# A change to a kernel

A Trainium2 kernel in raw Bass. Each change is traced through the code before it is run; then its result is given, and at the end why.

## The inputs

From the reference program:

~~~python
kernel_name = 'mk_metaformer_d2_conv_nchw256_r2_dd0124'
~~~

The reference program's inputs, by name, type and shape:

~~~text
x: float32 [4, 128, 32, 32]
L0_conv_offset_w: float32 [27, 128, 3, 3]
L0_conv_offset_b: float32 [27]
L0_conv_dcn_w: float32 [128, 128, 3, 3]
L0_ffn_attention_mask: float32 [8, 1, 1, 2048]
L0_ffn_wr: float32 [128, 1]
L0_ffn_br: float32 [1]
L0_ffn_w1: float32 [128, 512]
L0_ffn_b1: float32 [512]
L0_ffn_w2: float32 [512, 128]
L0_ffn_b2: float32 [128]
L1_conv_weight: float32 [128, 128, 3, 3]
L1_ffn_W_gat: float32 [128, 16]
L1_ffn_att_src: float32 [4, 4]
L1_ffn_att_dst: float32 [4, 4]
L1_ffn_b_gat: float32 [16]
L1_ffn_ln_gamma: float32 [16]
L1_ffn_ln_beta: float32 [16]
L1_ffn_W1: float32 [4, 128, 256]
L1_ffn_b1: float32 [4, 256]
L1_ffn_W2: float32 [4, 256, 128]
L1_ffn_b2: float32 [4, 128]
L1_ffn_edge_index: int32 [2, 524288]
~~~

## The kernel

This version passes the check below. Parts that the changes do not touch are left out, as marked.

~~~python
from collections import namedtuple
from contextlib import ExitStack
import numpy as np
import concourse.bass as bass
from concourse import mybir
F32 = mybir.dt.float32
BF16 = mybir.dt.bfloat16
I32 = mybir.dt.int32
ALU = mybir.AluOpType
ACT = mybir.ActivationFunctionType
AX_X = mybir.AxisListType.X
P = 128
# ... lines 13 to 15 left out
NODES = IMGS * POS
CHUNK = 512
CHUNKS = NODES // CHUNK
# ... lines 19 to 23 left out
GROUP = 4
WIN = 8
# ... lines 26 to 40 left out
BATCH = 96
BCHUNKS = 64
KEPT2 = BCHUNKS * 8
ROUND = 16
# ... lines 45 to 50 stand in the diff
KEY_PART = 1024
# ... lines 52 to 55 left out
HEADS = 4
EXPERTS = 4
HE = HEADS * EXPERTS
ROW = HE + HEADS
PARTS = EXPERTS + 1
SUMS = (PARTS + 1) * HEADS
HIS = TILES
PIECE = 16
PIECES = KEPT1 // PIECE // IMGS
LayerNorm = namedtuple("LayerNorm", "eps turns mean_ready centred squared var_ready std_ready inv_ready spread normed")
def metaformer_kernel(nc, a, out):
    with ExitStack() as ctx:
        def sb(name, shape, dt=F32):
            return ctx.enter_context(nc.sbuf_tensor(name, shape, dt))
        def sem(name):
            return ctx.enter_context(nc.semaphore(name))
        banks = ctx.enter_context(nc.psum_tensor("banks", [P, 8, CHUNK], F32))
        ps = [banks[:, i, :] for i in range(8)]
        bank_of = lambda i, p=slice(0, P): banks[p, bass.ds(i, 1), :].rearrange("p o c -> p (o c)")
        X = sb("X", [P, CHUNKS, CHUNK])
        T = sb("T", [P, CHUNKS, CHUNK])
# ... lines 77 to 81 left out
        sq = sb("sq", [P, 2, CHUNK])
        shared_buf = sb("shared", [P, 4096])
# ... lines 84 to 87 left out
        ident = sb("ident", [P, P])
        mean_w = sb("mean_w", [P, P])
        eps = sb("eps", [P, 2])
        k_bias = sb("k_bias", [P, 4])
# ... lines 92 to 97 stand in the diff
        taps_w = sb("taps_w", [P, 2 * TAPS * P])
        w_dcn = taps_w[:, 0:TAPS * P]
        shared = shared_buf
# ... lines 101 to 112 left out
        small = sb("small", [P, 3072])
# ... lines 114 to 142 left out
        generic = sb("generic", [P, MAX_BATCHES * BATCH])
        offs = scratch[:, 2 * ECOLS:2 * ECOLS + TILES * 32].rearrange("p (t k) -> p t k", k=32)
        off_rows = sq[0:32, :, :]
        def hat_space(t):
            hats, rest = (t[:, o:o + SRC_T * TAPS * WIN].rearrange("p (a r) -> p a r", r=WIN) for o in (0, 576))
            xs, x_rest = (t[:, o:o + SRC_T * TAPS].rearrange("p (t k) -> p t k", k=TAPS) for o in (1152, 1224))
            cols = [t[:, o:o + 1024].bitcast(BF16).rearrange("p (t k) -> p t k", k=2 * P) for o in (1296, 2320)]
# ... lines 150 to 157 left out
        round_k = sb("round_k", [P, ROUND])
        neg_lo = sb("neg_lo", [P, 1])
# ... lines 160 to 167 stand in the diff
        hi_b = sb("hi_b", [P, KEPT1], BF16)
        left_i = sb("left_i", [P, 2, 8], I32)
# ... lines 170 to 177 left out
        table_d = nc.dram_tensor("table_d", (NODES, ROW), F32, kind="Internal").ap()
        w_gat = sb("w_gat", [P, HE])
        att = sb("att", [P, 2, HE])
        gat_v = sb("gat_v", [P, 3, HE])
        table = shared[:, 2048:2688].rearrange("p (t f) -> p t f", f=ROW)
        prod = shared[:, 2688:3200].rearrange("p (t f) -> p t f", f=HE)
        table_d_dst = nc.dram_tensor("table_d_dst", (NODES, HEADS), F32, kind="Internal").ap()
        a_dst = sb("a_dst", [P, HIS, HEADS])
        bucket_dst = sb("bucket_dst", [P, HIS, HEADS])
        last_row = sb("last_row", [P, ROW])
        s_max = sb("s_max", [P, HIS, HEADS])
        m_run = sb("m_run", [P, HIS, HEADS])
# ... lines 190 to 202 stand in the diff
        m_pad = sq[:, :, :].rearrange("p a b -> p (a b)")[:, 0:HEADS * P + 1]
        m_scan = m_pad[:, 1:HEADS * P + 1]
# ... lines 205 to 212 stand in the diff
        node_run = scratch[:, 2 * NODES:2 * NODES + HIS * PARTS * HEADS].rearrange("p (t j h) -> p t j h", j=PARTS, h=HEADS)
        node_w = vals2[:, :, :, :].rearrange("p a k f -> p (a k f)")[:, 0:2 * HIS * HEADS].rearrange("p (a t h) -> p a t h", a=2, h=HEADS)
        agg_2 = shared[:, 3200:3200 + HIS * HE].rearrange("p (t f) -> p t f", f=HE)
# ... lines 216 to 226 stand in the diff
                 TEN[:, 0:2, :, :].rearrange("p a b c -> p (a b c)"), TEN[:, 2:4, :, :].rearrange("p a b c -> p (a b c)")]
        y_exp = [y.rearrange("p (i c) -> p i c", c=CHUNK) for y in y_exp]
        def image(t):
            return t[:, :, :].rearrange("p (n h) c -> p n (h c)", n=IMGS)
        x_in, wa_in, wb_in = sem("x_in"), sem("wa_in"), sem("wb_in")
        made = sem("made")
        padded = sem("padded")
        turned_stds = sem("turned_stds")
# ... lines 235 to 238 left out
        hats_ready, rows_turned, rows_done, sel_made, far_sel, reps_made = (sem(n) for n in (
# ... lines 240 to 252 left out
        passed = sem("passed")
# ... lines 254 to 257 left out
        batches_known, batch_ready, turned, turned_out, batch_known = (sem(n) for n in (
            "batches_known", "batch_ready", "turned", "turned_out", "batch_known"))
        batch_in, generic_made, generic_out = sem("batch_in"), sem("generic_made"), sem("generic_out")
        round_ready, round_stored, rounds_known = sem("round_ready"), sem("round_stored"), sem("rounds_known")
        r2_chain, summed_last = sem("r2_chain"), sem("summed_last")
        r_chain, rb_chain, b_chain = sem("r_chain"), sem("rb_chain"), sem("b_chain")
        feat_ready, t_chain, table_ready, table_out, last_in = (sem(n) for n in (
            "feat_ready", "t_chain", "table_ready", "table_out", "last_in"))
# ... lines 266 to 279 stand in the diff
            yield f, (k, h)
# ... lines 281 to 293 left out
        def _(sp):
# ... lines 295 to 341 left out
            ways = sp.value_load(num[0:1, N_WAYS:N_WAYS + 1], min_val=1, max_val=WAYS)
            rest = sp.value_load(num[0:1, N_REST:N_REST + 1], min_val=0, max_val=MAX_ROUNDS // WAYS - 1)
            def load_slots(first, count, landed):
                with sp.Fori(0, count) as r:
                    sp.dma_start(slot_k[:, bass.ds(r * ROUND, ROUND)],
                                 rounds_d[bass.ds(first + r, 1)].rearrange("o p s -> (o p) s")).then_inc(key1_in, 16)
                sp.wait_ge(key1_in, landed)
                sp.sem_inc(keys_there, 1)
            load_slots(0, ways, ways * 16)
            sp.wait_ge(cv_ready, CHUNKS)
# ... lines 352 to 363 stand in the diff
                    sp.wait_ge(ends_ready, k + 1)
                    sp.sem_inc(passed, 1)
                    load_slots(k * WAYS + WAYS, WAYS, k * (WAYS * 16) + 2 * WAYS * 16)
                sp.nop()
            for n in range(IMGS):
                sp.wait_ge(res4, 2 * n + 2)
                sp.dma_start(out[n].rearrange("c h w -> c (h w)"), image(X)[:, n, :]).then_inc(stored, 16)
            sp.wait_ge(stored, 16 * IMGS)
        @block.gpsimd
        def _(pool):
# ... lines 374 to 382 left out
            nc.gpsimd.affine_select(out=ident[:, :], in_=ident[:, :], compare_op=ALU.not_equal, fill=1.0, base=0,
                                    pattern=[[-1, P]], channel_multiplier=1).then_inc(made, 1)
# ... lines 385 to 404 left out
            nc.gpsimd.affine_select(out=below[:, :, :], in_=below[:, :, :], compare_op=ALU.is_gt, fill=0.0, base=0,
                                    pattern=[[1, EXPERTS], [-1, EXPERTS]], channel_multiplier=0).then_inc(made2, 1)
# ... lines 407 to 413 left out
            def select_rows(taps, at, width, step, first, signal, done):
                rows = sel[:, at:at + width, :].rearrange("p a b -> p (a b)").rearrange("p (k w c) -> p k w c", k=taps, w=WIN if step > 0 else 1)
                for s in range(3):
                    nc.gpsimd.affine_select(out=rows, in_=rows, compare_op=ALU.not_equal, fill=1.0, base=-first - WIN * s,
                                            pattern=[[-3 * WIN, taps], [-step, rows.shape[2]], [0, rows.shape[3]]],
                                            channel_multiplier=1).then_inc(signal, 1)
                    pool.wait_ge(signal, done + s + 1)
            nc.gpsimd.memset(sel[:, :, :], 0.0).then_inc(sel_made, 1)
            pool.wait_ge(sel_made, 1)
# ... lines 423 to 425 left out
            for s in range(3):
# ... lines 427 to 432 stand in the diff
            pool.wait_ge(rows_turned, 4 * IMGS)
            nc.gpsimd.memset(generic[:, :], 0.0).then_inc(made2, 1)
            pool.wait_ge(counted, 1)
            nc.gpsimd.partition_all_reduce(counts_max[:, :], counts[:, :], P, bass.bass_isa.ReduceOp.max).then_inc(reduced, 1)
            pool.wait_ge(counted, 2)
            nc.gpsimd.partition_all_reduce(counts_max[:, :], counts[:, :], P, bass.bass_isa.ReduceOp.max).then_inc(reduced, 1)
# ... lines 439 to 467 left out
            for n in range(IMGS):
                for h in range(2):
                    i = 2 * n + h
                    pool.wait_ge(ln2.normed, i + 3)
                    nc.gpsimd.tensor_copy(XP[:, n, 1 + HROWS * h:1 + HROWS * (h + 1), 1:1 + SIDE],
                                          T[:, i, :].rearrange("p (r c) -> p r c", c=SIDE)).then_inc(padded, 1)
            batches = pool.value_load(num[0:1, N_BATCH:N_BATCH + 1], min_val=1, max_val=MAX_BATCHES)
            with pool.Fori(0, batches) as b:
                for k in range(2):
                    pool.wait_ge(counted, 2 * b + 3 + k)
# ... lines 478 to 484 stand in the diff
                for half in range(2):
                    pool.wait_ge(idx1_ready, asked + half + 1)
# ... lines 487 to 514 stand in the diff
                nc.scalar.activation(warm[:, 0:1], eps[:, ln.eps:ln.eps + 1], ACT.Sqrt)
                def square(i):
# ... lines 517 to 519 left out
                    nc.scalar.activation(squares[:, i % 6, :], T[:, i, :], ACT.Square).then_inc(ln.squared, 1)
# ... lines 521 to 531 left out
            def key_tests(q):
                cols = bass.ts(q, KEY_PART)
# ... lines 534 to 633 left out
            with act.Fori(0, IMGS) as n:
                for h in range(2):
                    i = 2 * n + h
                    for c in range(HID):
                        act.wait_ge(h_ready, HID * i + c + 1)
                        nc.scalar.activation(hid[h][:, c, :], ps[4 + c % 2][:, :], ACT.Gelu_apprx_tanh,
                                             bias=f_b1[:, c:c + 1]).then_inc(gelu_done, 1)
# ... lines 641 to 647 left out
            with act.Fori(0, batches) as b:
                act.wait_ge(batch_ready, b + 1)
                for q in range(BATCH // 4):
                    act.wait_ge(turned, b * (BATCH // 4) + q + 2)
                    nc.scalar.activation(routed[:, q * CHUNK:(q + 1) * CHUNK], ps[4 + q % 2][:, :], ACT.Relu,
                                         bias=neg_lo[:, :]).then_inc(turned_out, 1)
# ... lines 654 to 657 left out
            act.sem_inc(my_done, 2)
            def hidden(i, e):
                v = EXPERTS * i + e
                act.wait_ge(my_ready, v + 1)
                for c in range(2):
                    act.wait_ge(mid_ready, 2 * v + c + 1)
                    nc.scalar.activation(mid[:, e % 2, c, :], ps[2 + c][:, :], ACT.Gelu, bias=m_b1[:, e, c:c + 1]).then_inc(mid_done, 1)
# ... lines 665 to 671 stand in the diff
# ... lines 672 to 675 left out
            def slot_sums(R):
                for k, t in enumerate((v_den, decay)):
                    act.wait_ge(e_ask, R * 3 + k + 1)
# ... lines 679 to 686 left out
            nc.scalar.activation(node_w, node_w, ACT.Exp).then_inc(f_exp, 1)
# ... lines 688 to 692 left out
            i = CHUNKS - 1
            hidden(i, 0)
# ... lines 695 to 701 stand in the diff
            act.wait_ge(f_ask, 3)
# ... lines 703 to 708 stand in the diff
                dve.sem_inc(ln.centred, 2)
                for i in range(CHUNKS):
# ... lines 711 to 713 left out
                    nc.vector.tensor_tensor(T[:, i, :], X[:, i, :], ps[i % 2][:, :], ALU.subtract).then_inc(ln.centred, 1)
# ... lines 715 to 726 left out
            def chained(s_, first=0, apart=False):
                n = [0]
                def run(ins):
                    n[0] += 1
                    ins.then_inc(s_, 1)
                    dve.wait_ge(s_, first + n[0])
                    if apart:
                        dve.sem_inc(passed, 1)
                return run, n
# ... lines 736 to 1004 left out
            with dve.Fori(0, IMGS) as n:
# ... lines 1006 to 1028 left out
                for h in range(2):
                    i = 2 * n + h
                    dve.wait_ge(fin_a, i + 1)
# ... lines 1032 to 1038 stand in the diff
                dve.sem_inc(batch_ready, 1)
                for c in range(BATCH // 16):
                    dve.wait_ge(turned_out, b * (BATCH // 4) + 4 * (c + 1) + 2)
                    dve.sem_inc(passed, 1)
# ... lines 1043 to 1055 left out
                dve.sem_inc(passed, 1)
                before = dve.value_load(num[0:1, N_ALL:N_ALL + 1], min_val=0, max_val=MAX_ROUNDS)
                dve.wait_ge(round_stored, before * 16 + 16)
# ... lines 1059 to 1064 stand in the diff
                with dve.If(full > 0):
# ... lines 1066 to 1076 left out
                dve.sem_inc(passed, 1)
# ... lines 1078 to 1080 left out
                whole, more = num[:, N_UA:N_UB + 1], num[:, N_MORE:N_MORE + 1]
                run(nc.vector.tensor_scalar(whole, e_ab, float(WAYS - 1), None, ALU.add))
                run(nc.vector.tensor_scalar(whole, whole, 3, None, ALU.logical_shift_right))
                run(nc.vector.tensor_tensor(more, num[:, N_UA:N_UA + 1], num[:, N_UB:N_UB + 1], ALU.add))
# ... lines 1085 to 1090 stand in the diff
                run(nc.vector.tensor_copy(num[:, N_BASE:N_BASE + 1], num[:, N_ALL:N_ALL + 1]))
                run(nc.vector.tensor_tensor(num[:, N_ALL:N_ALL + 1], num[:, N_ALL:N_ALL + 1], num[:, N_EA:N_EA + 1], ALU.add))
# ... lines 1093 to 1097 left out
                def emit(at, part, place=None):
                    step, _ = chained(r2_chain, at * 5, True)
# ... lines 1100 to 1115 left out
                    dve.nop()
# ... lines 1117 to 1122 stand in the diff
            nc.vector.memset(m_pad[:, 0:1], 0.0)
# ... lines 1124 to 1130 left out
            with dve.Fori(0, IMGS) as n:
                for h in range(2):
                    i = 2 * n + h
# ... lines 1134 to 1148 stand in the diff
                step(nc.vector.tensor_copy(his, slot_int))
                step(nc.vector.tensor_tensor(diff[:, 1:P], his[:, 1:P], his[:, 0:P - 1], ALU.not_equal))
                step(nc.vector.tensor_scalar(ends[:, P - 1:P], his[:, P - 1:P], 1.0, None, ALU.add))
                step(nc.vector.scalar_tensor_tensor(ends[:, 0:P - 1], his[:, 0:P - 1], 1.0, diff[:, 1:P], ALU.add, ALU.mult))
# ... lines 1153 to 1184 stand in the diff
                step(nc.vector.scalar_tensor_tensor(z_all, z_all, 0.2, z_all, ALU.mult, ALU.max))
# ... lines 1186 to 1203 left out
            def slot_merge(R):
# ... lines 1205 to 1217 left out
                dve.wait_ge(e_exp, R * 3 + 3)
                dve.sem_inc(passed, 1)
                step(nc.vector.tensor_tensor(node_run, node_run, grown(0), ALU.mult))
# ... lines 1221 to 1230 stand in the diff
            for k, o in ((0, table[:, :, HE:ROW]), (1, a_dst[:, :, :])):
# ... lines 1232 to 1237 stand in the diff
            run(nc.vector.scalar_tensor_tensor(cand[:, :, :], cand[:, :, :], 0.2, cand[:, :, :], ALU.mult, ALU.max))
# ... lines 1239 to 1242 left out
            run(nc.vector.tensor_tensor(s_max[:, :, :], s_max[:, :, :], pen[:, :].unsqueeze(2).to_broadcast([P, HIS, HEADS]), ALU.add))
            run(nc.vector.tensor_tensor(m_run[:, :, :], cand[:, :, :], s_max[:, :, :], ALU.max))
# ... lines 1245 to 1257 stand in the diff
            dve.wait_ge(f_exp, 1)
            run(nc.vector.tensor_tensor(node_w[:, 1, :, :], node_w[:, 1, :, :], to_last[:, :].unsqueeze(2).to_broadcast([P, HIS, HEADS]), ALU.mult))
# ... lines 1260 to 1263 left out
            run(nc.vector.tensor_tensor(node_run[:, :, 1:PARTS, :], node_run[:, :, 1:PARTS, :], by_expert(prod[:, :, :]), ALU.add))
# ... lines 1265 to 1273 stand in the diff
            agg = agg_2
# ... lines 1275 to 1278 left out
            row = lambda k: gat_v[:, k:k + 1, :].to_broadcast([P, HIS, HE])
# ... lines 1280 to 1298 stand in the diff
            run(nc.vector.tensor_tensor(square(0), other, mine, ALU.is_gt))
# ... lines 1300 to 1307 left out
            dve.wait_ge(f_exp, 3)
            run(nc.vector.scalar_tensor_tensor(gate[:, :, :], cand[:, :, :], 1.5, gate[:, :, :], ALU.is_lt, ALU.mult))
            run(nc.vector.tensor_reduce(stat[:, 3, :], gate[:, :, :], AX_X, ALU.add))
# ... lines 1311 to 1331 stand in the diff
                return nc.tensor.matmul(o, l, r, start=start, stop=stop, **kw)
            def norm(ln, res, credit):
                def mean(i):
# ... lines 1335 to 1338 left out
                    mm(ps[i % 2][:, :], mean_w[:, :], X[:, i, :], True, True).then_inc(ln.mean_ready, 1)
# ... lines 1340 to 1593 left out
            def hidden(i, e):
                v = EXPERTS * i + e
                for c in range(2):
                    pe.wait_ge(mid_done, 2 * v + c + 1)
                    mm(ps[2 + c][:, :], m_w1[:, e, c * P:(c + 1) * P], T[:, i, :], True, True).then_inc(mid_ready, 1)
            def expert_out(i, e):
# ... lines 1600 to 1607 stand in the diff
# ... lines 1608 to 1611 left out
            def turn_ends(R):
                pe.wait_ge(ends_ready, R + 1)
                nc.tensor.transpose(ps[7][:, 0:P], ends, ident[:, :]).then_inc(ends_turned, 1)
# ... lines 1615 to 1636 left out
            with pe.If(rest > 0):
                with pe.Fori(0, rest) as k:
                    turn_ends(k + 1)
                    pe.wait_ge(oh_ready, k + 2)
                    pe.sem_inc(passed, 1)
                    slot_sums(k + 1)
# ... lines 1643 to 1656 stand in the diff
    "f_w1": ("L0_ffn_w1", (P, HID * P)), "f_b1": ("L0_ffn_b1", (P, HID)),
    "edges": ("L1_ffn_edge_index", (2, EDGES)), "w_gat": ("L1_ffn_W_gat", (P, HE)),
# ... lines 1659 to 1665 stand in the diff
# ... lines 1666 to 1675 left out
    for name, (source, shape) in _WEIGHTS.items():
# ... lines 1677 to 1679 left out
        elif name == "f_b1":
            w = w.reshape(HID, P).T
# ... lines 1682 to 1688 stand in the diff
# ... lines 1689 to 1692 left out
~~~

## The check

Each version is built for the chip and then run in the instruction-level simulator with its race detector on. The run must end, and the outputs must be finite and agree with the reference within bounds. A version can fail by a data race, a semaphore race, a deadlock, NaN or inf, wrong values, a read of memory that it has not written, or a refusal by the build. The simulator fills memory that was never written with NaN and refuses most reads of bytes that still belong to an earlier tile.

## Change 1, to the kernel above

~~~diff
--- before.py
+++ after.py
@@ -45,6 +45,9 @@
 HALFR = ROUND // 2
 MAX_BATCHES = -(-ECOLS // BATCH)
 WAYS = P // ROUND
+STEP = 8
+HALF_STEP = STEP // 2
+STEPS = P // STEP
 MAX_ROUNDS = ECOLS * P // ROUND
 LAST = NODES - 1
 NONE = -8192.0
@@ -92,6 +95,7 @@
         ones_b = sb("ones_b", [P, P], BF16)
         later = sb("later", [P, P])
         rows_g = sb("rows_g", [P, 2, HALFR, ROW])
+        rows_step = rows_g[:, 0, :, :].rearrange("p (a k) f -> p a k f", a=2)
         vals2 = sb("vals2", [P, 2, HALFR, ROW])
         w_off = rows_g[:, :, :, :].rearrange("p a k f -> p (a k f)")[:, 0:TAPS * 32].rearrange("p (k c) -> p k c", c=32)
         b_off = sb("b_off", [32, 1])
@@ -160,8 +164,8 @@
         counts = sb("counts", [P, 2])
         rest_n = sb("rest_n", [P, BATCH * P // ECOLS])
         counts_max = sb("counts_max", [P, 2])
-        num = sb("num", [P, 14], I32)
-        N_LEFT, N_A, N_B, N_BATCH, N_EA, N_EB, N_BASE, N_ALL, N_FAR, N_WAYS, N_REST, N_UA, N_UB, N_MORE = range(14)
+        num = sb("num", [P, 15], I32)
+        N_LEFT, N_A, N_B, N_BATCH, N_EA, N_EB, N_BASE, N_ALL, N_FAR, N_WAYS, N_REST, N_UA, N_UB, N_MORE, N_STEPS = range(15)
         lane = sb("lane", [P, P])
         lane_b = sb("lane_b", [P, P], BF16)
         lo_b = sb("lo_b", [P, KEPT1], BF16)
@@ -190,13 +194,13 @@
         pen = sb("pen", [P, HIS])
         cand = sb("cand", [P, HIS, HEADS])
         g_idx = sb("g_idx", [P, ROUND], I32)
-        per_hi = sb("per_hi", [P, HEADS, HIS])
         slot_f = sel[:, :, :].rearrange("p a b -> p (a b)").bitcast(F32)
         reset = slot_f[:, 0:HEADS * P]
         diff, ends, his = (slot_f[:, o:o + P] for o in (512, 640, 768))
-        slot_idx = slot_f[:, 896:896 + P + ROUND].bitcast(I32)
+        slot_idx = slot_f[:, 896:896 + P + STEP].bitcast(I32)
         slot_int = slot_f[:, 1040:1040 + P].bitcast(I32)
         slot_k = slot_f[:, 1168:1168 + P]
+        slot_lo = slot_f[:, 1296:1296 + P].bitcast(I32)
         z_all = kept2[:, :]
         z_by_head = z_all.rearrange("p (h s) -> p h s", h=HEADS)
         feat_s = taps_w[:, 0:HE * P].rearrange("p (f s) -> p f s", f=HE)
@@ -205,8 +209,8 @@
         decay = f_w1[:, :]
         v_den = f_w2[:, :, :].rearrange("p c d -> p (c d)")
         v_agg = shared[:, 0:HE * P]
-        oh_slots = shared[:, 3200:3200 + ROUND * HIS].rearrange("p (k t) -> p k t", t=HIS)
-        pick_grid = shared[:, 0:ROUND * HEADS * HIS].rearrange("p (k h t) -> p k h t", h=HEADS, t=HIS)
+        oh_slots = shared[:, 3200:3200 + STEP * HIS].rearrange("p (k t) -> p k t", t=HIS)
+        pick_grid = shared[:, 0:STEP * HEADS * HIS].rearrange("p (k h t) -> p k h t", h=HEADS, t=HIS)
         sums_t = small[:, :].rearrange("p (n f) -> p n f", f=SUMS)
         oh_ends = generic[:, 0:P * HIS].rearrange("p (n t) -> p n t", t=HIS)
         node_new = shared[:, 3200:3200 + HIS * SUMS].rearrange("p (t f) -> p t f", f=SUMS)
@@ -216,11 +220,17 @@
         m_w1 = pads[:, 2048:3072].rearrange("p (e h) -> p e h", e=EXPERTS)
         m_b1 = sb("m_b1", [P, EXPERTS, 2])
         m_w2 = pads[:, 3072:4096].rearrange("p (e k d) -> p e k d", e=EXPERTS, k=2)
-        m_b2 = sb("m_b2", [P, EXPERTS])
+        m_b2 = sb("m_b2", [P, P])
         below = sb("below", [P, EXPERTS, EXPERTS])
         stat = sb("stat", [P, 4, HIS])
         score = sb("score", [P, HIS, EXPERTS])
         gate = sb("gate", [P, HIS, EXPERTS])
+        own_tiles = sb("own_tiles", [P, HIS])
+        gat_g = sb("gat_g", [P, HE])
+        gat_b = sb("gat_b", [P, EXPERTS])
+        gate_t = sq[:, 0, 0:P]
+        gate_rows = [generic[:, o:o + CHUNK].rearrange("p (j n) -> p j n", n=P) for o in (0, CHUNK)]
+        gate_diag = [t[:, 0:2048].rearrange("p (j e n) -> p j e n", e=EXPERTS, n=P) for t in (shared, small)]
         pair = shared[:, 0:1024].rearrange("p (a t f) -> p a t f", a=2, t=HIS)
         mid = pads[:, 0:4 * CHUNK].rearrange("p (a b c) -> p a b c", a=2, b=2)
         y_exp = [scratch[:, 0:NODES], scratch[:, NODES:2 * NODES],
@@ -266,14 +276,15 @@
         key1_in, idx1_ready, rows1_in, max1_done, m1_chain = (sem(n) for n in (
             "key1_in", "idx1_ready", "rows1_in", "max1_done", "m1_chain"))
         rows_landed = [[rows1_in, sem("rows1_b")], [sem("rows2_in"), sem("rows2_b")]]
-        adst_ready, adst_out, adst_in, keys_there = (sem(n) for n in ("adst_ready", "adst_out", "adst_in", "keys_there"))
+        adst_ready, adst_in, keys_there = (sem(n) for n in ("adst_ready", "adst_in", "keys_there"))
         ends_ready, ends_turned, oh_ready, k_chain, s_chain = (sem(n) for n in (
             "ends_ready", "ends_turned", "oh_ready", "k_chain", "s_chain"))
         e_ask, e_exp, scanned, sums_turned, sums_kept, summed = (sem(n) for n in (
             "e_ask", "e_exp", "scanned", "sums_turned", "sums_kept", "summed"))
         f_exp, f_ask = sem("f_exp"), sem("f_ask")
         mid_ready, mid_done, my_ready, my_done = sem("mid_ready"), sem("mid_done"), sem("my_ready"), sem("my_done")
-        gates_known, gates_ready, gated, gated_b, res4 = (sem(n) for n in ("gates_known", "gates_ready", "gated", "gated_b", "res4"))
+        gates_known, rows_gated, diag_dve, diag_act, gated, res4 = (sem(n) for n in (
+            "gates_known", "rows_gated", "diag_dve", "diag_act", "gated", "res4"))
         def unit_fills(s):
             k, h = (s // 2 + 1) % TAPS, s % 2
             f = 2 * k + k // 3 + h + (1 if k % 3 else 0)
@@ -352,12 +363,12 @@
             sp.dma_start(m_w1[:, :, :], a["m_w1"].rearrange("e c h -> c e h")).then_inc(wd_in, 16)
             sp.dma_start(m_w2[:, :, :, :], a["m_w2"].rearrange("e (k p) d -> p e k d", p=P)).then_inc(wd_in, 16)
             sp.wait_ge(table_ready, 1)
-            sp.dma_start(table_d.rearrange("(t p) f -> p t f", p=P), table[:, :, :]).then_inc(table_out, 16)
+            sp.dma_start(table_d.rearrange("(p t) f -> p t f", p=P), table[:, :, :]).then_inc(table_out, 16)
             sp.wait_ge(adst_ready, 1)
-            sp.dma_start(table_d_dst.rearrange("(t p) h -> p t h", p=P), a_dst[:, :, :]).then_inc(adst_out, 16)
+            sp.dma_start(table_d_dst.rearrange("(t p) h -> p t h", p=P), a_dst[:, :, :]).then_inc(adst_in, 16)
             sp.wait_ge(table_out, 16)
             sp.dma_start(last_row[:, :], table_d[LAST].partition_broadcast(P)).then_inc(last_in, 16)
-            sp.wait_ge(adst_out, 16)
+            sp.wait_ge(adst_in, 16)
             sp.dma_start(bucket_dst[:, :, :], table_d_dst.rearrange("(p t) h -> p t h", t=HIS)).then_inc(adst_in, 16)
             with sp.If(rest > 0):
                 with sp.Fori(0, rest) as k:
@@ -427,6 +438,11 @@
                 nc.gpsimd.affine_select(out=x_rows, in_=x_rows, compare_op=ALU.not_equal, fill=1.0, base=-X_AT - s,
                                         pattern=[[-3, TAPS], [0, P]], channel_multiplier=1).then_inc(sel_made, 1)
                 pool.wait_ge(sel_made, 8 + s)
+            nc.gpsimd.memset(own_tiles[:, :], 1.0).then_inc(sel_made, 1)
+            for base, step in ((0, -EXPERTS), (EXPERTS - 1, EXPERTS)):
+                pool.wait_ge(sel_made, 11 if base == 0 else 12)
+                nc.gpsimd.affine_select(out=own_tiles[:, :], in_=own_tiles[:, :], compare_op=ALU.is_ge, fill=0.0, base=base,
+                                        pattern=[[step, HIS]], channel_multiplier=1 if base == 0 else -1).then_inc(sel_made, 1)
             pool.wait_ge(off_ready, CHUNKS)
             nc.gpsimd.tensor_copy(lane_pair, lane_b[:, :].unsqueeze(2).to_broadcast([P, P, 2])).then_inc(reps_made, 1)
             pool.wait_ge(hats_ready, IMGS + 1)
@@ -478,7 +494,7 @@
                     pool.sem_inc(passed, 1)
                     nc.gpsimd.partition_all_reduce(counts_max[:, :], counts[:, :], P, bass.bass_isa.ReduceOp.max).then_inc(reduced, 1)
             pool.wait_ge(rounds_known, 1)
-            ways = pool.value_load(num[0:1, N_WAYS:N_WAYS + 1], min_val=1, max_val=WAYS)
+            steps = pool.value_load(num[0:1, N_STEPS:N_STEPS + 1], min_val=1, max_val=STEPS)
             rest = pool.value_load(num[0:1, N_REST:N_REST + 1], min_val=0, max_val=MAX_ROUNDS // WAYS - 1)
             pool.wait_ge(table_out, 16)
             def gather(asked, free):
@@ -487,28 +503,25 @@
                     pool.sem_inc(passed, 1)
                     pool.wait_ge(max1_done, free + half + 1)
                     pool.sem_inc(passed, 1)
-                    for k in range(HALFR):
-                        c = half * HALFR + k
-                        pool.indirect_dma_start(rows_g[:, half, k, :], None, table_d,
-                                                bass.IndirectOffsetOnAxis(ap=g_idx[:, c:c + 1], axis=0)).then_inc(rows_landed[half][k // GROUP], 16)
-            with pool.Fori(0, ways) as r:
+                    for k in range(HALF_STEP):
+                        c = half * HALF_STEP + k
+                        pool.indirect_dma_start(rows_step[:, half, k, :], None, table_d,
+                                                bass.IndirectOffsetOnAxis(ap=g_idx[:, c:c + 1], axis=0)).then_inc(rows_landed[half][k // 2], 16)
+            with pool.Fori(0, steps) as r:
                 gather(2 * r, 2 * r)
             with pool.If(rest > 0):
                 with pool.Fori(0, rest) as k:
-                    with pool.Fori(0, WAYS) as r:
-                        gather(k * (2 * WAYS + 2) + (2 * WAYS + 2) + 2 * r, k * (2 * WAYS) + 2 * WAYS + 2 * r)
+                    with pool.Fori(0, STEPS) as r:
+                        gather(k * (2 * STEPS + 2) + (2 * STEPS + 2) + 2 * r, k * (2 * STEPS) + 2 * STEPS + 2 * r)
                     pool.nop()
                 pool.nop()
-            with pool.Fori(0, CHUNKS) as i:
-                pool.wait_ge(gated, EXPERTS * (i + 1) + 2)
-                pool.sem_inc(passed, 1)
-                for e in (0, 2):
-                    nc.gpsimd.tensor_tensor(y_exp[e][:, bass.ds(i, 1), :], y_exp[e][:, bass.ds(i, 1), :],
-                                            y_exp[e + 1][:, bass.ds(i, 1), :], ALU.add).then_inc(gated_b, 1)
-                pool.wait_ge(gated_b, 3 * i + 2)
-                pool.sem_inc(passed, 1)
-                nc.gpsimd.tensor_tensor(y_exp[0][:, bass.ds(i, 1), :], y_exp[0][:, bass.ds(i, 1), :],
-                                        y_exp[2][:, bass.ds(i, 1), :], ALU.add).then_inc(gated_b, 1)
+            pool.wait_ge(gates_known, 3)
+            pool.wait_ge(sel_made, 13)
+            for i in range(CHUNKS):
+                if i >= 2:
+                    pool.wait_ge(gated, i - 1)
+                nc.gpsimd.tensor_tensor(gate_rows[i % 2], gate_t.unsqueeze(1).to_broadcast([P, CHUNK // P, P]),
+                                        own_tiles[:, 4 * i:4 * i + 4].unsqueeze(2).to_broadcast([P, CHUNK // P, P]), ALU.mult).then_inc(rows_gated, 1)
         @block.scalar
         def _(act):
             def norm(ln, between=None):
@@ -665,7 +678,7 @@
             def expert_out(i, e):
                 v = EXPERTS * i + e
                 act.wait_ge(my_ready, v + 3)
-                nc.scalar.activation(y_exp[e][:, i, :], ps[4 + e % 2][:, :], ACT.Identity, bias=m_b2[:, e:e + 1]).then_inc(my_done, 1)
+                nc.scalar.copy(y_exp[e][:, i, :], ps[4 + e % 2][:, :]).then_inc(my_done, 1)
             with act.Fori(0, CHUNKS - 1) as i:
                 hidden(i, 0)
                 for e in range(1, EXPERTS):
@@ -695,7 +708,7 @@
             hidden(i, 1)
             expert_out(i, 0)
             act.wait_ge(f_ask, 2)
-            nc.scalar.activation(stat[:, 1, :], stat[:, 1, :], ACT.Sqrt, bias=eps[:, 1:2]).then_inc(f_exp, 1)
+            nc.scalar.activation(stat[:, 1, :], stat[:, 1, :], ACT.Sqrt, bias=eps[:, 1:2], scale=1.0 / HE).then_inc(f_exp, 1)
             hidden(i, 2)
             expert_out(i, 1)
             hidden(i, 3)
@@ -703,6 +716,14 @@
             nc.scalar.activation(gate[:, :, :], gate[:, :, :], ACT.Exp).then_inc(f_exp, 1)
             expert_out(i, 2)
             expert_out(i, 3)
+            act.wait_ge(gates_known, 2)
+            nc.scalar.copy(gate_t, ps[0][:, 0:P]).then_inc(gates_known, 1)
+            for i in range(CHUNKS):
+                if i >= 2:
+                    act.wait_ge(gated, i - 1)
+                for e in range(EXPERTS):
+                    last = nc.scalar.activation(gate_diag[i % 2][:, 3, e, :], ident[:, :], ACT.Copy, scale=gate[:, 4 * i + 3, e:e + 1])
+                last.then_inc(diag_act, 1)
         @block.vector
         def _(dve):
             def norm(ln, res, credit, between=(None, None)):
@@ -1032,7 +1053,7 @@
                     dve.wait_ge(fin_b, i + 1)
                     nc.vector.tensor_tensor(X[:, i, :], X[:, i, :], YF[:, i, :], ALU.add).then_inc(res2, 1)
             norm(ln2, res2, 0)
-            BATCH_STEPS = 30
+            BATCH_STEPS = 33
             dve.sem_inc(round_stored, 16)
             with dve.Fori(0, batches) as b:
                 run, n = chained(b_chain, b * BATCH_STEPS, True)
@@ -1059,6 +1080,9 @@
                 dve.sem_inc(passed, 1)
                 e_ab = num[:, N_EA:N_EB + 1]
                 run(nc.vector.tensor_scalar(e_ab, counts_max[:, :], float(ROUND - 1), None, ALU.add))
+                steps_ = num[:, N_STEPS:N_STEPS + 1]
+                run(nc.vector.tensor_scalar(steps_, counts_max[:, 0:1], float(STEP - 1), None, ALU.add))
+                run(nc.vector.tensor_scalar(steps_, steps_, 3, None, ALU.logical_shift_right))
                 run(nc.vector.tensor_scalar(e_ab, e_ab, 4, None, ALU.logical_shift_right))
                 run(nc.vector.memset(counts[:, 1:2], 0.0))
                 full = dve.value_load(num[0:1, N_EB:N_EB + 1], min_val=0, max_val=(1 << 17) // ROUND)
@@ -1085,6 +1109,7 @@
                 run(nc.vector.tensor_tensor(more, more, num[:, N_BATCH:N_BATCH + 1], ALU.add))
                 nc.vector.tensor_scalar(whole, whole, float(WAYS), None, ALU.mult)
                 run(nc.vector.tensor_scalar(more, more, -2.0, 1.0, ALU.add, ALU.min))
+                run(nc.vector.scalar_tensor_tensor(steps_, more, float(STEPS), steps_, ALU.mult, ALU.max))
                 run(nc.vector.tensor_tensor(num[:, N_UA:N_UA + 1], num[:, N_UA:N_UA + 1], more, ALU.mult))
                 run(nc.vector.tensor_tensor(num[:, N_EA:N_EA + 1], num[:, N_EA:N_EA + 1], num[:, N_UA:N_UA + 1], ALU.max))
                 run(nc.vector.tensor_copy(num[:, N_EB:N_EB + 1], num[:, N_UB:N_UB + 1]))
@@ -1117,6 +1142,7 @@
                 assert n[0] == BATCH_STEPS
                 dve.nop()
             run, _ = chained(t_chain)
+            run(nc.vector.tensor_scalar(num[:, N_STEPS:N_STEPS + 1], num[:, N_STEPS:N_STEPS + 1], 1.0, float(STEPS), ALU.max, ALU.min))
             nc.vector.memset(slot_k, 0.0)
             nc.vector.memset(diff, 1.0)
             nc.vector.memset(slot_idx, 0)
@@ -1134,15 +1160,17 @@
                     dve.wait_ge(cv_ready, i + 1)
                     nc.vector.tensor_tensor(X[:, i, :], X[:, i, :], bank_of(i), ALU.add).then_inc(res3, 1)
             norm(ln3, res3, 2)
-            SLOT_KEYS, SLOT_ROUND = 11, 3 + 2 * 3
+            SLOT_KEYS, SLOT_STEP = 13, 3 + 2 * 3
             def slot_keys(R):
                 step, n = chained(k_chain, R * SLOT_KEYS, True)
                 dve.wait_ge(keys_there, R + 1)
                 dve.sem_inc(passed, 1)
                 step(nc.vector.tensor_scalar(slot_int, slot_k, -1.0, None, ALU.add))
-                step(nc.vector.tensor_scalar(slot_idx[:, 0:P], slot_int, LAST, None, ALU.bitwise_and))
+                step(nc.vector.tensor_scalar(slot_lo, slot_int, P - 1, 5, ALU.bitwise_and, ALU.logical_shift_left))
+                step(nc.vector.tensor_scalar(slot_idx[:, 0:P], slot_int, 7, HIS - 1, ALU.arith_shift_right, ALU.bitwise_and))
+                step(nc.vector.tensor_tensor(slot_idx[:, 0:P], slot_idx[:, 0:P], slot_lo, ALU.add))
                 for half in range(2):
-                    halves = slice(half * HALFR, (half + 1) * HALFR)
+                    halves = slice(half * HALF_STEP, (half + 1) * HALF_STEP)
                     step(nc.vector.tensor_copy(g_idx[:, halves], slot_idx[:, halves]))
                     dve.sem_inc(idx1_ready, 1)
                 step(nc.vector.tensor_scalar(slot_int, slot_int, 12, None, ALU.arith_shift_right))
@@ -1153,32 +1181,40 @@
                 dve.sem_inc(ends_ready, 1)
                 step(nc.vector.tensor_scalar(reset.rearrange("p (h s) -> p h s", h=HEADS), diff.unsqueeze(1).to_broadcast([P, HEADS, P]),
                                              0.5, -2.0 * BIG, ALU.subtract, ALU.mult))
-                dve.wait_ge(ends_turned, R + 1)
-                dve.sem_inc(passed, 1)
-                step(nc.vector.tensor_tensor(oh_ends, ps[7][:, 0:P].unsqueeze(2).to_broadcast([P, P, HIS]),
-                                             lane[:, 1:HIS + 1].unsqueeze(1).to_broadcast([P, P, HIS]), ALU.is_equal))
-                dve.sem_inc(oh_ready, 1)
-                assert n[0] == SLOT_KEYS
-            def slot_round(R, r):
-                g = R * WAYS + r
-                step, n = chained(m1_chain, g * SLOT_ROUND, True)
-                step(nc.vector.tensor_tensor(oh_slots, his[:, bass.ds(r * ROUND, ROUND)].unsqueeze(2).to_broadcast([P, ROUND, HIS]),
-                                             lane[:, 0:HIS].unsqueeze(1).to_broadcast([P, ROUND, HIS]), ALU.is_equal))
-                step(nc.vector.tensor_tensor(pick_grid, oh_slots.unsqueeze(2).to_broadcast([P, ROUND, HEADS, HIS]),
-                                             per_hi[:, :, :].unsqueeze(1).to_broadcast([P, ROUND, HEADS, HIS]), ALU.mult))
-                step(nc.vector.tensor_reduce(z_by_head[:, :, bass.ds(r * ROUND, ROUND)].rearrange("p h k -> p k h"), pick_grid, AX_X, ALU.add))
-                for half in range(2):
-                    at = r * ROUND + half * HALFR
+                def slot_ends():
+                    dve.wait_ge(ends_turned, R + 1)
+                    dve.sem_inc(passed, 1)
+                    step(nc.vector.tensor_tensor(oh_ends, ps[7][:, 0:P].unsqueeze(2).to_broadcast([P, P, HIS]),
+                                                 lane[:, 1:HIS + 1].unsqueeze(1).to_broadcast([P, P, HIS]), ALU.is_equal))
+                    dve.sem_inc(oh_ready, 1)
+                    assert n[0] == SLOT_KEYS
+                return slot_ends
+            def slot_step(R, r):
+                g = R * STEPS + r
+                step, n = chained(m1_chain, g * SLOT_STEP, True)
+                def rows_in(half):
+                    at = r * STEP + half * HALF_STEP
                     for landed in rows_landed[half]:
-                        dve.wait_ge(landed, g * (16 * GROUP) + 16 * GROUP)
+                        dve.wait_ge(landed, g * (16 * 2) + 16 * 2)
                         dve.sem_inc(passed, 1)
-                    step(nc.vector.tensor_copy(g_idx[:, half * HALFR:(half + 1) * HALFR], slot_idx[:, bass.ds(at + ROUND, HALFR)]))
+                    step(nc.vector.tensor_copy(g_idx[:, half * HALF_STEP:(half + 1) * HALF_STEP], slot_idx[:, bass.ds(at + STEP, HALF_STEP)]))
                     dve.sem_inc(idx1_ready, 1)
-                    step(nc.vector.tensor_copy(feat_s[:, :, bass.ds(at, HALFR)], rows_g[:, half, :, 0:HE].rearrange("p k f -> p f k")))
-                    step(nc.vector.tensor_tensor(z_by_head[:, :, bass.ds(at, HALFR)], z_by_head[:, :, bass.ds(at, HALFR)],
-                                                 rows_g[:, half, :, HE:ROW].rearrange("p k h -> p h k"), ALU.add))
+                    step(nc.vector.tensor_copy(feat_s[:, :, bass.ds(at, HALF_STEP)], rows_step[:, half, :, 0:HE].rearrange("p k f -> p f k")))
+                def logits_in(half):
+                    cols = bass.ds(r * STEP + half * HALF_STEP, HALF_STEP)
+                    step(nc.vector.tensor_tensor(z_by_head[:, :, cols], z_by_head[:, :, cols],
+                                                 rows_step[:, half, :, HE:ROW].rearrange("p k h -> p h k"), ALU.add))
                     dve.sem_inc(max1_done, 1)
-                assert n[0] == SLOT_ROUND
+                rows_in(0)
+                step(nc.vector.tensor_tensor(oh_slots, his[:, bass.ds(r * STEP, STEP)].unsqueeze(2).to_broadcast([P, STEP, HIS]),
+                                             lane[:, 0:HIS].unsqueeze(1).to_broadcast([P, STEP, HIS]), ALU.is_equal))
+                step(nc.vector.tensor_tensor(pick_grid, oh_slots.unsqueeze(2).to_broadcast([P, STEP, HEADS, HIS]),
+                                             bucket_dst[:, :, :].rearrange("p t h -> p h t").unsqueeze(1).to_broadcast([P, STEP, HEADS, HIS]), ALU.mult))
+                step(nc.vector.tensor_reduce(z_by_head[:, :, bass.ds(r * STEP, STEP)].rearrange("p h k -> p k h"), pick_grid, AX_X, ALU.add))
+                logits_in(0)
+                rows_in(1)
+                logits_in(1)
+                assert n[0] == SLOT_STEP
             SLOT_SCANS, SLOT_MERGE = 5 + 1 + PARTS, 10
             def slot_scans(R):
                 step, n = chained(s_chain, R * (SLOT_SCANS + SLOT_MERGE), True)
@@ -1221,10 +1257,13 @@
                 step(nc.vector.tensor_tensor(parts, parts, grown(1), ALU.mult))
                 step(nc.vector.tensor_tensor(node_run, node_run, parts, ALU.add))
                 assert n[0] == SLOT_MERGE
-            run, _ = chained(t_chain, 4)
+            run, _ = chained(t_chain, 5)
             run(nc.vector.memset(feat_s, 0.0))
-            slot_keys(0)
+            slot_ends = slot_keys(0)
             dve.wait_ge(wc_in, WC)
+            run(nc.vector.tensor_scalar(gat_g[:, :], gat_v[:, 1, :], 1.0 / HEADS, None, ALU.mult))
+            run(nc.vector.tensor_reduce(gat_b[:, :], gat_v[:, 2, :].rearrange("p (h e) -> p e h", h=HEADS), AX_X, ALU.add))
+            run(nc.vector.tensor_scalar(gat_b[:, :], gat_b[:, :], 1.0 / HEADS, None, ALU.mult))
             dve.wait_ge(feat_ready, 1)
             feats = table[:, :, 0:HE]
             run(nc.vector.tensor_copy(feats, ps[0][:, :].rearrange("p (t f) -> p t f", f=HE)))
@@ -1232,6 +1271,7 @@
                 run(nc.vector.tensor_tensor(prod[:, :, :], feats, att[:, k:k + 1, :].to_broadcast([P, HIS, HE]), ALU.mult))
                 run(nc.vector.tensor_reduce(o, prod[:, :, :].rearrange("p t (h e) -> p t h e", h=HEADS), AX_X, ALU.add))
                 dve.sem_inc((table_ready, adst_ready)[k], 1)
+            dve.sem_inc(max1_done, 2)
             a_src = table[:, :, HE:ROW]
             run(nc.vector.tensor_scalar(pen[:, :], to_last[:, :], 0.5, -BIG, ALU.is_lt, ALU.mult))
             run(nc.vector.tensor_tensor(cand[:, :, :], a_src, a_dst[:, :, :], ALU.add))
@@ -1245,13 +1285,12 @@
             run(nc.vector.tensor_tensor(node_w[:, 0, :, :], cand[:, :, :], m_run[:, :, :], ALU.subtract))
             run(nc.vector.tensor_tensor(node_w[:, 1, :, :], s_max[:, :, :], m_run[:, :, :], ALU.subtract))
             dve.sem_inc(f_ask, 1)
-            dve.wait_ge(adst_in, 16)
-            run(nc.vector.tensor_copy(per_hi[:, :, :], bucket_dst[:, :, :].rearrange("p t h -> p h t")))
-            dve.sem_inc(max1_done, 2)
-            ways = dve.value_load(num[0:1, N_WAYS:N_WAYS + 1], min_val=1, max_val=WAYS)
+            slot_ends()
+            dve.wait_ge(adst_in, 32)
+            steps = dve.value_load(num[0:1, N_STEPS:N_STEPS + 1], min_val=1, max_val=STEPS)
             rest = dve.value_load(num[0:1, N_REST:N_REST + 1], min_val=0, max_val=MAX_ROUNDS // WAYS - 1)
-            with dve.Fori(0, ways) as r:
-                slot_round(0, r)
+            with dve.Fori(0, steps) as r:
+                slot_step(0, r)
             slot_scans(0)
             by_expert = lambda t: t.rearrange("p t (h e) -> p t e h", h=HEADS)
             old = lambda k, n: node_w[:, k, :, :].unsqueeze(2).to_broadcast([P, HIS, n, HEADS])
@@ -1265,9 +1304,9 @@
             slot_merge(0)
             with dve.If(rest > 0):
                 with dve.Fori(0, rest) as k:
-                    slot_keys(k + 1)
-                    with dve.Fori(0, WAYS) as r:
-                        slot_round(k + 1, r)
+                    slot_keys(k + 1)()
+                    with dve.Fori(0, STEPS) as r:
+                        slot_step(k + 1, r)
                     slot_scans(k + 1)
                     slot_merge(k + 1)
                 dve.nop()
@@ -1280,19 +1319,16 @@
             wide = lambda k, w=HE: stat[:, k, :].unsqueeze(2).to_broadcast([P, HIS, w])
             run(nc.vector.tensor_tensor(prod[:, :, :], prod[:, :, :], row(0), ALU.add))
             run(nc.vector.tensor_reduce(stat[:, 0, :], prod[:, :, :], AX_X, ALU.add))
-            run(nc.vector.tensor_scalar(stat[:, 0, :], stat[:, 0, :], 1.0 / HE, None, ALU.mult))
-            run(nc.vector.tensor_tensor(prod[:, :, :], prod[:, :, :], wide(0), ALU.subtract))
+            run(nc.vector.scalar_tensor_tensor(prod[:, :, :], wide(0), -1.0 / HE, prod[:, :, :], ALU.mult, ALU.add))
             run(nc.vector.tensor_tensor(agg, prod[:, :, :], prod[:, :, :], ALU.mult))
             run(nc.vector.tensor_reduce(stat[:, 1, :], agg, AX_X, ALU.add))
-            run(nc.vector.tensor_scalar(stat[:, 1, :], stat[:, 1, :], 1.0 / HE, None, ALU.mult))
             dve.sem_inc(f_ask, 1)
+            run(nc.vector.tensor_tensor(prod[:, :, :], prod[:, :, :], gat_g[:, :].unsqueeze(1).to_broadcast([P, HIS, HE]), ALU.mult))
+            run(nc.vector.tensor_reduce(score[:, :, :], prod[:, :, :].rearrange("p t (h e) -> p t e h", h=HEADS), AX_X, ALU.add))
             dve.wait_ge(f_exp, 2)
             run(nc.vector.reciprocal(stat[:, 1, :], stat[:, 1, :]))
-            run(nc.vector.tensor_tensor(prod[:, :, :], prod[:, :, :], wide(1), ALU.mult))
-            run(nc.vector.tensor_tensor(prod[:, :, :], prod[:, :, :], row(1), ALU.mult))
-            run(nc.vector.tensor_tensor(prod[:, :, :], prod[:, :, :], row(2), ALU.add))
-            run(nc.vector.tensor_reduce(score[:, :, :], prod[:, :, :].rearrange("p t (h e) -> p t e h", h=HEADS), AX_X, ALU.add))
-            run(nc.vector.tensor_scalar(score[:, :, :], score[:, :, :], 1.0 / HEADS, None, ALU.mult))
+            run(nc.vector.tensor_tensor(score[:, :, :], score[:, :, :], wide(1, EXPERTS), ALU.mult))
+            run(nc.vector.tensor_tensor(score[:, :, :], score[:, :, :], gat_b[:, :].unsqueeze(1).to_broadcast([P, HIS, EXPERTS]), ALU.add))
             square = lambda k: pair[:, k, :, :].rearrange("p t (i j) -> p t i j", i=EXPERTS)
             other = score[:, :, :].unsqueeze(2).to_broadcast([P, HIS, EXPERTS, EXPERTS])
             mine = score[:, :, :].unsqueeze(3).to_broadcast([P, HIS, EXPERTS, EXPERTS])
@@ -1311,21 +1347,22 @@
             run(nc.vector.reciprocal(stat[:, 3, :], stat[:, 3, :]))
             run(nc.vector.tensor_tensor(gate[:, :, :], gate[:, :, :], wide(3, EXPERTS), ALU.mult))
             dve.sem_inc(gates_known, 1)
-            dve.wait_ge(my_done, 2 + CHUNKS * EXPERTS)
-            dve.sem_inc(gated, 2)
-            def gate_outputs(i):
-                for e in range(EXPERTS):
-                    v = EXPERTS * i + e
-                    dve.wait_ge(gates_ready, v + 1)
-                    nc.vector.tensor_tensor(y_exp[e][:, i, :], y_exp[e][:, i, :], ps[6 + e % 2][:, :], ALU.mult).then_inc(gated, 1)
+            def diagonals(i):
+                if i >= 2:
+                    dve.wait_ge(gated, i - 1)
+                nc.vector.tensor_tensor(gate_diag[i % 2][:, 0:3, :, :].rearrange("p j e n -> p (j e) n"),
+                                        ident[:, :].unsqueeze(1).to_broadcast([P, 3 * EXPERTS, P]),
+                                        gate[:, 4 * i:4 * i + 3, :].rearrange("p t e -> p (t e)").unsqueeze(2).to_broadcast([P, 3 * EXPERTS, P]),
+                                        ALU.mult).then_inc(diag_dve, 1)
             def add_outputs(i):
-                dve.wait_ge(gated_b, 3 * i + 3)
-                nc.vector.tensor_tensor(X[:, i, :], X[:, i, :], y_exp[0][:, i, :], ALU.add).then_inc(res4, 1)
-            gate_outputs(0)
-            with dve.Fori(1, CHUNKS) as i:
-                gate_outputs(i)
-                add_outputs(i - 1)
-            add_outputs(CHUNKS - 1)
+                dve.wait_ge(gated, i + 1)
+                nc.vector.tensor_tensor(X[:, i, :], X[:, i, :], ps[6 + i % 2][:, :], ALU.add).then_inc(res4, 1)
+            diagonals(0)
+            diagonals(1)
+            for i in range(CHUNKS):
+                add_outputs(i)
+                if i + 2 < CHUNKS:
+                    diagonals(i + 2)
         @block.tensor
         def _(pe):
             def mm(o, l, r, start, stop, **kw):
@@ -1600,8 +1637,9 @@
                 v = EXPERTS * i + e
                 pe.wait_ge(mid_done, 2 * v + 4)
                 pe.wait_ge(my_done, v + 1)
-                for c in range(2):
-                    last = mm(ps[4 + e % 2][:, :], m_w2[:, e, c, :], mid[:, e % 2, c, :], c == 0, c == 1)
+                for j in range(CHUNK // P):
+                    for c in range(2):
+                        last = mm(ps[4 + e % 2][:, j * P:(j + 1) * P], mid[:, e % 2, c, j * P:(j + 1) * P], m_w2[:, e, c, :], c == 0, c == 1)
                 last.then_inc(my_ready, 1)
             def experts(i):
                 hidden(i, 0)
@@ -1643,14 +1681,22 @@
                 pe.nop()
             experts(CHUNKS - 1)
             pe.wait_ge(gates_known, 1)
+            nc.tensor.transpose(ps[0][:, 0:P], gate[:, :, :].rearrange("p t e -> p (t e)"), ident[:, :]).then_inc(gates_known, 1)
             for i in range(CHUNKS):
-                for e in range(EXPERTS):
-                    pe.wait_ge(gated, EXPERTS * i + e + 1)
-                    for j in range(CHUNK // P):
-                        t = i * (CHUNK // P) + j
-                        last = nc.tensor.transpose(ps[6 + e % 2][:, j * P:(j + 1) * P],
-                                                   gate[:, t, e:e + 1].to_broadcast([P, P]), ident[:, :])
-                    last.then_inc(gates_ready, 1)
+                pe.wait_ge(my_done, 2 + EXPERTS * (i + 1))
+                if i >= 2:
+                    pe.wait_ge(res4, i - 1)
+                out_ = ps[6 + i % 2]
+                pe.wait_ge(rows_gated, i + 1)
+                mm(out_, m_b2[:, :], gate_rows[i % 2].rearrange("p j n -> p (j n)"), True, False, skip_group_check=True)
+                pe.wait_ge(diag_dve, i + 1)
+                for j in range(CHUNK // P):
+                    if j == 3:
+                        pe.wait_ge(diag_act, i + 1)
+                    for e in range(EXPERTS):
+                        last = mm(out_[:, j * P:(j + 1) * P], y_exp[e][:, i, j * P:(j + 1) * P], gate_diag[i % 2][:, j, e, :], False, False,
+                                  skip_group_check=True)
+                last.then_inc(gated, 1)
 _WEIGHTS = {
     "w_off": ("L0_conv_offset_w", (P, TAPS, 3 * TAPS)), "b_off": ("L0_conv_offset_b", (3 * TAPS,)),
     "w_dcn": ("L0_conv_dcn_w", (P, TAPS * P)), "wr": ("L0_ffn_wr", (P, 1)), "br": ("L0_ffn_br", (1,)),
@@ -1659,7 +1705,7 @@
     "att_src": ("L1_ffn_att_src", (HE,)), "att_dst": ("L1_ffn_att_dst", (HE,)), "b_gat": ("L1_ffn_b_gat", (HE,)),
     "ln_gamma": ("L1_ffn_ln_gamma", (HE,)), "ln_beta": ("L1_ffn_ln_beta", (HE,)),
     "m_w1": ("L1_ffn_W1", (EXPERTS, P, 2 * P)), "m_b1": ("L1_ffn_b1", (P, EXPERTS, 2)),
-    "m_w2": ("L1_ffn_W2", (EXPERTS, 2 * P, P)), "m_b2": ("L1_ffn_b2", (P, EXPERTS)),
+    "m_w2": ("L1_ffn_W2", (EXPERTS, 2 * P, P)), "m_b2": ("L1_ffn_b2", (P, P)),
     "f_w2": ("L0_ffn_w2", (HID * P, P)), "f_b2": ("L0_ffn_b2", (P,)), "w_conv": ("L1_conv_weight", (P, TAPS, P)),
 }
 def kernel(**inputs):
@@ -1682,7 +1728,7 @@
         elif name == "m_b1":
             w = w.reshape(EXPERTS, 2, P).transpose(2, 0, 1)
         elif name == "m_b2":
-            w = w.T
+            w = np.tile(w, (HIS, 1))
         arrays[name] = np.ascontiguousarray(w).reshape(shape)
     a = {k: nc.dram_tensor(f"in_{k}", v.shape, mybir.dt.from_np(v.dtype), kind="ExternalInput").ap()
          for k, v in arrays.items()}
~~~

### Trace

1. Hunks in order.
- Constants: `STEP = 8`, `HALF_STEP = 4`, `STEPS = 16`.
- Buffers: `rows_step` is a view of `rows_g`; `num` gets column `N_STEPS`; `per_hi` goes; `slot_idx` shrinks and `slot_lo` is added in `sel`; `oh_slots` and `pick_grid` are halved; `m_b2` becomes [P, P]; `own_tiles`, `gat_g`, `gat_b` and views `gate_t`, `gate_rows`, `gate_diag` are new.
- Semaphores: `adst_out` folds into `adst_in`; `rows_gated`, `diag_dve`, `diag_act` replace `gates_ready`, `gated_b`.
- SP: `table_d` is stored as "(p t) f".
- Pool: builds `own_tiles`, gathers by steps of 8, and makes `gate_rows`.
- ACT: plain copy to `y_exp`, scaled Sqrt, copy to `gate_t`, quarter of each diagonal.
- DVE: `N_STEPS`, new index arithmetic, `slot_ends` deferred, `slot_step`, shorter norm, diagonals, final add.
- PE: transposed expert output, gate transpose to `ps[0]`, bias plus diagonal matmuls into `ps[6]`/`ps[7]`.
- Host: `m_b2` is tiled.

2. Sizes. `table` is 640 columns over `ROW` = 20, so HIS = 32, NODES = 4096, CHUNKS = 8. SBUF growth is 496 + 128 + 64 + 16 + 4 bytes less 512 for `per_hi`, about 196 bytes; the total cannot be formed. `slot_idx` ends at 896 + 136 = 1032, below `slot_int` at 1040. `slot_k` ends at 1296, where `slot_lo` starts. The declaration of `sel` is left out.

3. Does the index match the new table layout? Node n = t*128 + p is now row p*32 + t. `slot_lo` is (n & 127) << 5, and `slot_idx` is (n >> 7) & 31 plus `slot_lo`. For n = 129 this is 32 + 1 = 33, which is p = 1, t = 1. An empty slot gives -1, so 4064 + 31 = 4095, in bounds. `table_d[LAST]` is p = 127, t = 31, still node 4095. Closed.

4. `adst_in`: SP stores `a_dst`, waits 16, then issues the load of `bucket_dst`, and DVE waits 32. Only one DMA is ever in flight on it, so the shared semaphore does not let a count fill early. `pick_grid` reads `bucket_dst` only after the wait for 32.

5. Chain counts. `SLOT_KEYS`: `slot_int`, `slot_lo`, two on `slot_idx`, two copies, the shift, `his`, `diff`, two on `ends`, `reset`, `oh_ends` make 13. `SLOT_STEP`: two `rows_in` of 2, three for the pick, two `logits_in` make 9. `BATCH_STEPS` gets three new runs, 33. `t_chain` gets one run before the second `chained`, so 5 replaces 4. All agree.

6. Gather handshake. `slot_keys` gives `idx1_ready` 2, each step 2 more. Pool at r = 0 waits 1 and 2; at r = 1, 3 and 4; at r = 15, 31 and 32. After 16 steps it is 34, and the next `slot_keys` makes 36; the rest loop first asks 35, matching `(2 * STEPS + 2)`. `max1_done` starts at 2; r = 1 half 0 asks 3, given by `logits_in(0)` of step 0. First rest gather asks 33, given at step 15, half 0. Each landed semaphore gets two DMAs per step, 32, and the wait is `g * 32 + 32`. The next two are held by `max1_done`, so full counts are meant. The last index copy reads 124 + 8 to 136, inside `slot_idx`.

7. Is the step count consistent between engines? Pool and DVE both load `N_STEPS`. With one batch and one round, steps = ceil(c/8), at most twice the ways. With more, `steps_` becomes 16, which the rest formulas need. The clamp is the first run after the batch loop; the increment of `rounds_known` is left out, so its place after the clamp is not visible. Columns past steps * 8 hold empty slots, as columns past ways * 16 did; `feat_s` is zeroed, and their `his` = -1 gives `ends` = 0, which `lane[:, 1:HIS + 1]` never matches.

8. Does deferring `slot_ends` risk `ps[7]` or a cycle? It needs only `ends_turned`, whose PE instruction needs only `ends_ready`, incremented in `slot_keys`. Experts use banks 2 to 5. The PE order between is partly left out; nothing printed writes `ps[7]` there.

9. Norm arithmetic. Centring is `wide(0) * (-1/HE) + prod`. `stat[:, 1, :]` holds the sum of squares and Sqrt uses `scale=1.0 / HE` with eps as bias, the same std. Score = (sum over heads of centred * gamma / 4) / std + (sum of beta) / 4. This equals the old mean, since std does not depend on the head. `gat_v` is read after `wc_in`; which load counts there is left out.

10. Expert output. `mid` as stationary and `m_w2` as moving give [node, d] in columns j. Each j opens with start and closes with c = 1 before the next j opens, so clearing the whole bank's bits, as the Trainium skill's PSUM page describes, harms no open group; finished data stays.

11. `own_tiles`: `sel_made` was 10 after the loop; the memset makes 11, the selects 12 and 13, each waited for. Conditions p - 4t >= 0 and 3 - p + 4t >= 0 keep p = 4t + e. The transpose of gate puts (t e) on partitions, and `np.tile(w, (HIS, 1))` gives row 4t + e the bias of e. So the first matmul gives sum over e of bias times gate for tiles 4i to 4i + 3.

12. Accumulation in `ps[6 + i % 2]`: the bias matmul starts over all 512 columns and sets their bits; sixteen matmuls with start False add. `y_exp` [n, d] against a diagonal gives [d, n] times gate. The Trainium skill's PSUM page lets a synchronised read happen without a last flag, and `last_mm` has no effect on the chip. Only one group is open in each bank. Values come out right.

13. Synchronisation of the tail. `gates_known` goes 1 (DVE), 2 (PE transpose), 3 (ACT copy); PE waits for 1, ACT for 2 and Pool for 3. Pool, i = 2, waits `gated` 1, so PE has left `gate_rows[0]`; i = 7 waits 6, chunk 5 done. DVE diagonal i + 2 follows `gated` i + 1. ACT i = 2 waits 1 as well. PE i = 2 waits `res4` 1, so DVE has read bank 6; i = 7 waits 6. `my_done` starts at 2 and reaches 34; PE asks 2 + 4(i + 1). DVE reads one bank while PE writes the other, so there is no collision.

14. Aliases. Could a diagonal overwrite something live? `shared`, `small` and `generic` held gating data read before `gates_known` 1; the remaining experts use T, `pads`, `scratch` and `TEN`. ACT writes its quarter only after `gates_known` 2. `gate_t` in `sq` displaces `m_pad`, whose work precedes the merge. The removed wait on `my_done` in DVE is replaced by PE's wait and `gated`.

15. Operand legality. ACT Copy with a [P, 1] `scale` is a per-partition pointer, which the ScalarE page allows; only the last of four carries `diag_act`, and ACT's queue is strict FIFO per that page, though completion order of writes is not stated there in so many words. Pool touches SBUF only. `pick_grid` has three free dimensions.

16. Weighing. No fault was reached. The riskiest new accesses are the diagonals in `shared` and `small`, closed by `pe.wait_ge(gated...)`-side counts, more exactly `if i >= 2: dve.wait_ge(gated, i - 1)` and its ACT twin. Residual risk lies in the left-out `rounds_known` and `sel` lines and in the single `diag_act` increment. The forecast is a pass.

Verdict before the run: it passes the check (chance of passing: 77 in 100).

### Result

The version passed the check. It also gave the right result on a Trainium2 chip.

## Why change 1 passed

A near version failed with a data race:

~~~text
RaceCondition: Single-core race (core 0)
READ(gat_b) without proper synchronization with prior op WRITE(gat_b) which is DVE instruction #1059, but this READ is only synchronized with DVE instructions through #1058.
Prior Instruction I-4485 : DVE TensorReduce wait:S[t_chain]>=6 out=[dt.float32@gat_b_set:[[4, 128], [1, 4]]] in=[dt.float32@gat_v_set+32:[[48, 128], [1, 4], [4, 4]]] op=AluOpType.add axis=AxisListType.X  update:S[t_chain]++1
[cut]
~~~

From that version to this one:

~~~diff
--- before.py
+++ after.py
@@ -1258,5 +1258,5 @@
                 step(nc.vector.tensor_tensor(node_run, node_run, parts, ALU.add))
                 assert n[0] == SLOT_MERGE
-            run, _ = chained(t_chain, 4)
+            run, _ = chained(t_chain, 5)
             run(nc.vector.memset(feat_s, 0.0))
             slot_ends = slot_keys(0)
@@ -1688,4 +1688,6 @@
                     pe.wait_ge(res4, i - 1)
                 out_ = ps[6 + i % 2]
+                pe.wait_ge(rows_gated, i + 1)
+                mm(out_, m_b2[:, :], gate_rows[i % 2].rearrange("p j n -> p (j n)"), True, False, skip_group_check=True)
                 pe.wait_ge(diag_dve, i + 1)
                 for j in range(CHUNK // P):
@@ -1693,8 +1695,7 @@
                         pe.wait_ge(diag_act, i + 1)
                     for e in range(EXPERTS):
-                        mm(out_[:, j * P:(j + 1) * P], y_exp[e][:, i, j * P:(j + 1) * P], gate_diag[i % 2][:, j, e, :], e == 0, False,
-                           skip_group_check=True)
-                pe.wait_ge(rows_gated, i + 1)
-                mm(out_, m_b2[:, :], gate_rows[i % 2].rearrange("p j n -> p (j n)"), False, True, skip_group_check=True).then_inc(gated, 1)
+                        last = mm(out_[:, j * P:(j + 1) * P], y_exp[e][:, i, j * P:(j + 1) * P], gate_diag[i % 2][:, j, e, :], False, False,
+                                  skip_group_check=True)
+                last.then_inc(gated, 1)
 _WEIGHTS = {
     "w_off": ("L0_conv_offset_w", (P, TAPS, 3 * TAPS)), "b_off": ("L0_conv_offset_b", (3 * TAPS,)),
~~~

The change adds a run to the first `t_chain` section, the clamp on `N_STEPS`. `chained` waits for `first + n[0]`, so the next section must start one higher: `run, _ = chained(t_chain, 5)`.

The near version kept 4. Its memset of `feat_s` then waits for 5 and the `gat_g` run for 6, the `wait:S[t_chain]>=6` on the TensorReduce. The reduce is followed by a wait for 7, but with five earlier increments the memset, `gat_g` and the reduce make 6, 7 and 8. So 7 is met before the reduce finishes, and the scaling of `gat_b` reads it unordered: the message's pair, synchronised through #1058 but not #1059. The rule comes from the code and the message. The Trainium skill's VectorE page also says the drain does not make a same-engine read-after-write safe.

The other differing hunk held a second fault, which the printed message does not report; it is read from the code. Starting at every `e == 0` clears the whole bank's written bits, by the PSUM page. After the start of j = 3 the bits of columns 0 to 383 are clear, so a closing bias matmul without start overwrites those sums. This version starts once, with the bias matmul over all 512 columns, and every later matmul adds.

The trace in hindsight. The forecast was right. Step 5 decided it: "`t_chain` gets one run before the second `chained`, so 5 replaces 4", the very number the near version had wrong. Step 12 closed the other place, the single start before sixteen adding matmuls. Step 16 named the diagonals as the riskiest access instead, so the weight lay elsewhere than the near failure.

Two steps need a note. Step 15 takes the strict FIFO of ACT's queue from the ScalarE page; the PSUM and TensorE pages state it. Step 16 first names a `pe.wait_ge(gated...)`, which this version no longer has: PE raises `gated`, and DVE, ACT and Pool wait on it, as the step's own correction says for DVE and ACT. Neither point changes the forecast.

Steps 2, 7, 8 and 9 rested partly on left-out lines: the size of `sel`, the place of `rounds_known`, the order on `ps[7]` and the count on `wc_in`. Step 15 left open the single `diag_act` increment. The simulator's pass settles these for the checked inputs; the run on a chip gave right values.

To carry over. When a change adds an instruction to a counted semaphore chain, recount the starting value of every later section on that semaphore, since a base one too low leaves each wait satisfied by the previous instruction. When a matmul group is rearranged within one PSUM bank, check that a start flag does not clear bits a later adding matmul needs.
